# A change to a kernel

A Trainium2 kernel in raw Bass. Each change is traced through the code before it is run; then its result is given, and at the end why.

## The inputs

From the reference program:

~~~python
kernel_name = 'mk_gnn_resnorm_d4_gnn_r8_89de73'
~~~

The reference program's inputs, by name, type and shape:

~~~text
x: float32 [12500, 64]
src: int32 [200000]
dst: int32 [200000]
edge_type_33: int32 [200000]
edge_weight1: float32 [200000, 1]
L0_gnn_relation_emb: float32 [32, 64]
L1_gnn_msg_W: float32 [2, 64, 129]
L1_gnn_msg_b: float32 [2, 64]
L1_gnn_gru_Wih: float32 [2, 192, 64]
L1_gnn_gru_bih: float32 [2, 192]
L1_gnn_gru_Whh: float32 [2, 192, 64]
L1_gnn_gru_bhh: float32 [2, 192]
L2_gnn_W1_l: float32 [64, 16]
L2_gnn_b1: float32 [16]
L2_gnn_W1_r: float32 [64, 16]
L2_gnn_W2_l: float32 [16, 64]
L2_gnn_b2: float32 [64]
L2_gnn_W2_r: float32 [16, 64]
L3_gnn_W1_l: float32 [128, 64]
L3_gnn_b1: float32 [128]
L3_gnn_W1_r: float32 [128, 64]
L3_gnn_W2_l: float32 [64, 128]
L3_gnn_b2: float32 [64]
L3_gnn_W2_r: float32 [64, 128]
~~~

## The kernel

This version passes the check below. Parts that the changes do not touch are left out, as marked.

~~~python
import concourse.bass as bass
from concourse import mybir
from contextlib import ExitStack
FP32 = mybir.dt.float32
BF16 = mybir.dt.bfloat16
I32 = mybir.dt.int32
I16 = mybir.dt.int16
ALU = mybir.AluOpType
ACT = mybir.ActivationFunctionType
AX = mybir.AxisListType
P = 128
D = 64
N = 12500
NB = -(-N // P)
LAST = N - (NB - 1) * P
E = 200000
EP, EC = 125, E // 125
R = 32
G = 32
QG = G // 4
GROUPS = 52
TILES = GROUPS * G
assert TILES >= E // P + NB and GROUPS % 2 == 0
ITERS = GROUPS // 2
W = D + 2
TW = 100
C_EE, C_NE, C_A, C_PP = 96, 97, 98, 99
RW = D + 2
CH = 5
HC = 40
NCH = HC // CH
GITERS = EC // HC // 2
KB = 7
NITERS = NB // KB
# ... lines 35 to 42 left out
def build(nc, a, out):
    ctx = ExitStack()
    with ctx:
        def sb(name, shape, dt=FP32):
            return ctx.enter_context(nc.sbuf_tensor(name, shape, dt))
        def sem(name):
            return ctx.enter_context(nc.semaphore(name))
        payload = [nc.dram_tensor(f"payload_{k}", (TILES * P, 4), I32, kind="Internal").ap() for k in ("src", "dst")]
        block_rows = [nc.dram_tensor(f"block_rows_{k}", (2, TILES), I16, kind="Internal").ap() for k in ("src", "dst")]
        table_hyp = nc.dram_tensor("table_hyp", (NB * P, TW), FP32, kind="Internal").ap()
        table_lin = nc.dram_tensor("table_lin", (NB * P, D), FP32, kind="Internal").ap()
        xs = sb("xs", [P, NB, D])
        acc = sb("acc", [P, NB, W])
        tab = sb("tab", [P, NB, TW])
        rows = sb("rows", [P, 2, G, TW])
        onehot = sb("onehot", [P, 2, G, P])
        head0 = sb("head0", [P, G, TW])
        rel0 = sb("rel0", [P, G, RW])
        msg = sb("msg", [P, G, W])
# ... lines 62 to 66 left out
        rowoff = sb("rowoff", [1, 2, TILES], I16)
        degree = sb("degree", [P, NB, 2])
# ... lines 69 to 75 stand in the diff
        relT = sb("relT", [D, R])
        relblk = sb("relblk", [P, 4, RW])
# ... lines 78 to 90 left out
        flat_rows = rows[:, :, :, :].rearrange("p a b c -> p (a b c)")
        big = flat_rows[:, 0:NB * D].rearrange("p (b d) -> p b d", d=D)
        y = tab[:, :, :].rearrange("p a b -> p (a b)")[:, 0:NB * D].rearrange("p (b d) -> p b d", d=D)
# ... lines 94 to 103 stand in the diff
        start_f = flat_rows[:, 3000:3000 + CH * NB].rearrange("p (c b) -> p c b", b=NB)
        count_f = flat_rows[:, 3500:3500 + CH * NB].rearrange("p (c b) -> p c b", b=NB)
        bucket = flat_rows[:, 4000:4000 + 6 * NB].rearrange("p (k b) -> p k b", b=NB)
        bucket_i = flat_rows.bitcast(I32)[:, 4600:4600 + 2 * NB].rearrange("p (k b) -> p k b", b=NB)
# ... lines 108 to 116 stand in the diff
            at[0] += KB * width
            return v
# ... lines 119 to 145 stand in the diff
        for n in range(4):
            for m in ("blk_staged", "blk_transposed", "blk_copied", "blk_mid", "blk_mid_kept", "blk_made", "blk_act", "blk_act2", "blk_back"):
                S[m, n + 10] = sem(f"{m}_{n}")
        block = ctx.enter_context(nc.Block())
        EPB = 5
        def over(v, w):
            return v.unsqueeze(2).to_broadcast([v.shape[0], v.shape[1], w])
        def meet(eng, k):
            eng.drain().then_inc(arrived, 1)
            eng.wait_ge(arrived, EPB * k)
        def await_reg(eng, who, s, v):
# ... lines 157 to 166 stand in the diff
        slot = iter(range(SLOTS))
# ... lines 168 to 171 left out
        PA, PB, MS, EW, EO, SQ, RS = (run(n) for n in (2, 2, 2, 4, 4, 2, 2))
        OM, KC, XY, DD, DC, U1, U2, U3, A1, B1 = (run(1)[:, 0, :] for _ in range(10))
# ... lines 174 to 209 stand in the diff
                             block_rows[k].rearrange("k t -> (k t)").unsqueeze(0)).then_inc(loads, 16)
                n += 1
                sp.wait_ge(loads, n * 16)
# ... lines 213 to 223 stand in the diff
                sp.dma_start(dst.rearrange("(b p) c -> p b c", p=P), srcv).then_inc(stores, 16)
                stored += 16
                sp.wait_ge(stores, stored)
            load_rowoff(0)
            sp.wait_ge(S["q_kept", 0], NITERS)
# ... lines 229 to 231 left out
            sp.wait_ge(S["q_kept", 1], NITERS)
# ... lines 233 to 267 left out
            for l in range(2):
# ... lines 269 to 273 left out
                if l == 0:
                    sp.wait_ge(S["blk_back", 12], NITERS + 1)
                    store_table(table_lin, xs[:, :, :])
                    meet(sp, BN["c0b"])
                else:
                    sp.wait_ge(S["blk_back", 13], NITERS + 1)
                    sp.dma_start(out[0:(NB - 1) * P, :].rearrange("(b p) d -> p b d", p=P), xs[:, 0:NB - 1, :]).then_inc(stores, 16)
                    sp.dma_start(out[(NB - 1) * P:N, :], xs[0:LAST, NB - 1, :]).then_inc(stores, 16)
                    stored += 32
                    sp.wait_ge(stores, stored)
# ... lines 284 to 290 stand in the diff
                    for h in range(2):
                        await_reg(pool, "pool", S["staged", k], 2 * i + (h + 1))
# ... lines 293 to 308 stand in the diff
                        in_offset=bass.IndirectOffsetOnAxis(ap=pay[:, h, t, 0:1], axis=0)).then_inc(S["gathered", m][h], 16)
            def mix(m, g, h):
                hd, rl = head[h][:, :, 0:D], rel[h][:, :, 0:D]
# ... lines 312 to 318 stand in the diff
                    gather(m, 0, 0)
# ... lines 320 to 342 left out
            for l in range(2):
                run_pass(4 + 2 * l)
                meet(pool, BN[f"c{l}a"])
                run_pass(5 + 2 * l)
# ... lines 347 to 394 stand in the diff
                    nc.tensor.transpose(ps_sel[q % 2][:, j * P:j * P + P], onehot[:, h, 4 * q + j, :], ident[:, :])
                nc.tensor.transpose(ps_type[q % 2], type_hot[:, h, 4 * q:4 * q + 4, :].rearrange("p a b -> p (a b)"),
                                    ident[:, :]).then_inc(S["transposed", m], 1)
            def fetch(m, g, h, q):
                pe.load(regs, rowoff[0:1, 1, bass.ds(g * G + 4 * q, 4)])
                await_reg(pe, "pe", S["fetch_copied", m], g * QG + (q + 1))
                await_reg(pe, "pe", S["sel_copied", m], g * QG + (q + 1))
# ... lines 402 to 405 left out
                nc.tensor.matmul(ps_rel[q % 2][:, 0:4 * RW], type_t[:, q % 2, :],
# ... lines 407 to 413 stand in the diff
                    fetch(m, g, h, q - 1)
                fetch(m, g, h, QG - 1)
            def sum_group(m, g, h):
                hyp = m < 2
# ... lines 418 to 429 stand in the diff
                    with pe.Fori(0, ITERS - 1) as i:
# ... lines 431 to 436 left out
                    sum_group(m, GROUPS - 1, 1)
# ... lines 438 to 444 stand in the diff
            def gru(t):
                s = 10 + t
                def turn_blocks(step, h):
# ... lines 448 to 450 left out
                    for j in range(KB):
                        last = nc.tensor.transpose(bank[2 + j // 4][0:D + 3, (j % 4) * P:(j % 4) * P + P], st_xs[h][:, j, :], ident[:, :])
                    last.then_inc(S["blk_transposed", s], 1)
                def gates(step):
                    await_reg(pe, "pe", S["blk_copied", s], step + 1)
                    for j in range(KB):
                        o = bank[4 + j // 4][0:D, (j % 4) * P:(j % 4) * P + P]
                        nc.tensor.matmul(o, w_msg[:, t, :], st_uT[:, j, :], start=True, stop=False)
                        last = nc.tensor.matmul(o, w_cnt[:, t, :], st_xT[0:D + 3, j, :], start=False, stop=True)
# ... lines 460 to 477 left out
            def conv(l):
                s = 12 + l
                with pe.Fori(0, NITERS) as i:
                    await_reg(pe, "pe", S["blk_staged", s], i + 1)
                    for j in range(KB):
                        last = nc.tensor.transpose(bank[j // 4][:, (j % 4) * P:(j % 4) * P + P], st_u[:, j, :], ident[:, :])
                    last.then_inc(S["blk_transposed", s], 1)
                    await_reg(pe, "pe", S["blk_copied", s], i + 1)
                    for j in range(KB):
                        last = nc.tensor.matmul(bank[2 + j // 4][:, (j % 4) * P:(j % 4) * P + P], w_c1[:, l, :], st_uT[:, j, :],
                                                start=True, stop=True)
                    last.then_inc(S["blk_mid", s], 1)
                    await_reg(pe, "pe", S["blk_mid_kept", s], i + 1)
                    for j in range(KB):
# ... lines 492 to 498 stand in the diff
            meet(pe, BN["hop0"])
# ... lines 500 to 508 left out
            for l in range(2):
# ... lines 510 to 512 left out
                run_pass(5 + 2 * l)
# ... lines 514 to 523 stand in the diff
                    nc.scalar.activation(relblk[:, :, D + 1], relblk[:, :, D], ACT.Sqrt)
                nc.scalar.activation(stat[:, 1, :], stat[:, 0, :], ACT.Sqrt).then_inc(S["norms_done", k], 1)
# ... lines 526 to 535 stand in the diff
                    meet(act, BN[f"pass{m}"])
                    return
                act.sem_inc(S["fetch_copied", m], 2)
                def steps(g, h):
                    def copy_sel(q):
                        await_reg(act, "act", S["transposed", m], g * QG + (q + 1))
                        nc.scalar.copy(sel_t[:, q % 2, :], ps_sel[q % 2][:, :])
                        nc.scalar.copy(type_t[:, q % 2, :], ps_type[q % 2]).then_inc(S["sel_copied", m], 1)
                    def copy_fetch(q):
                        await_reg(act, "act", S["fetched", m], g * QG + (q + 1))
# ... lines 546 to 657 left out
        def _(dve):
            V = nc.vector
            def tt(o, x, y_, op, last=True):
                r = V.tensor_tensor(o, x, y_, op)
                if last:
                    dve.drain()
                return r
            def ts(o, x, c1, op1, c2=None, op2=None):
                if op2 is None:
                    V.tensor_scalar(o, x, c1, None, op1)
                else:
                    V.tensor_scalar(o, x, c1, c2, op1, op2)
                dve.drain()
            def stt(o, x, c, y_, o1, o2):
                V.scalar_tensor_tensor(out=o, in0=x, scalar=c, in1=y_, op0=o1, op1=o2)
                dve.drain()
            def recip(o, x):
                V.reciprocal(o, x)
                dve.drain()
# ... lines 677 to 730 stand in the diff
                V.tensor_copy(bucket_i[:, 0, :], bucket[:, 2, :])
# ... lines 732 to 741 left out
                for c in range(1, CH):
                    tt(start_f[:, c, :], start_f[:, c - 1, :], count_f[:, c - 1, :], ALU.add)
# ... lines 744 to 791 stand in the diff
                ts(stat[:, 1, :], stat[:, 1, :], MIN_NORM, ALU.max)
                dve.drain().then_inc(S["norms_asked", k], 1)
                dve.wait_ge(S["norms_done", k], 2)
                recip(stat[:, 3, :], stat[:, 1, :])
                tt(stat[:, 4, :], stat[:, 2, :], stat[:, 3, :], ALU.mult)
                V.tensor_copy(tab[:, :, C_NE], stat[:, 1, :])
# ... lines 798 to 809 stand in the diff
                dve.drain().then_inc(S["asked", m], 1)
# ... lines 811 to 816 left out
            def messages(m, g, h, between, meanwhile):
                t_, hd, rl, hot_ = rows[:, h, :, :], head[h], rel[h], type_hot[:, h, :, :]
# ... lines 819 to 972 left out
                V.memset(hd[:, :, D:D + 1], 1.0)
# ... lines 974 to 1000 stand in the diff
                messages(m, 2 * i + h, h, between, meanwhile)
# ... lines 1002 to 1009 stand in the diff
                    with dve.Fori(0, ITERS - 1) as i:
# ... lines 1011 to 1014 left out
                else:
                    with dve.Fori(0, ITERS) as i:
                        for h in range(2):
# ... lines 1018 to 1024 stand in the diff
                recip(stat[:, 2, :], stat[:, 2, :])
# ... lines 1026 to 1032 left out
            def layernorm(v, ask_s, done_s, done_n):
# ... lines 1034 to 1038 left out
                dve.drain().then_inc(ask_s, 1)
# ... lines 1040 to 1053 stand in the diff
            V.memset(flat_rel[:, 0:7 * P], 0.0)
            dve.drain().then_inc(cleared, 1)
# ... lines 1056 to 1161 left out
    x["iota"] = _np.tile(_np.arange(P, dtype=_np.float32), (P, 1))
# ... lines 1163 to 1173 left out
~~~

## The check

Each version is built for the chip and then run in the instruction-level simulator with its race detector on. The run must end, and the outputs must be finite and agree with the reference within bounds. A version can fail by a data race, a semaphore race, a deadlock, NaN or inf, wrong values, a read of memory that it has not written, or a refusal by the build. The simulator fills memory that was never written with NaN and refuses most reads of bytes that still belong to an earlier tile. The race detector takes semaphore waits and drains, with what follows from them, as order. Queue order serves between TensorE's matmuls and transposes, except in the row-tile case below; on another engine it does not order a compute instruction's write after an earlier compute instruction's read, whatever the distance. It also counts as data races, when nothing orders them, two engines on one PSUM bank and 32-partition quadrant, reads included; two matmuls from different row tiles of one tiling mode into one bank and quadrant; and two Pool instructions in which different Q7 cores both read or both write the same 16 partitions, the cores being counted from each operand's start partition. A wait on an engine's compute instruction covers its earlier compute instructions. Most reads of SBUF or PSUM bytes last written under another tensor's name are refused, padding included.

## Change 1, to the kernel above

~~~diff
--- before.py
+++ after.py
@@ -69,7 +69,6 @@
         stat = sb("stat", [P, 6, NB])
         iota = sb("iota", [P, P])
         ident = sb("ident", [P, P])
-        iota_bf = sb("iota_bf", [P, NB], BF16)
         before = sb("before", [P, P], BF16)
         notbefore = sb("notbefore", [P, P], BF16)
         ones_bf = sb("ones_bf", [P, P], BF16)
@@ -94,10 +93,11 @@
         flat_hot = onehot[:, :, :, :].rearrange("p a b c -> p (a b c)")
         hist = flat_hot.bitcast(BF16)[0:EP, 0:2 * HC * NB].rearrange("p (h c b) -> p h c b", h=2, b=NB)
         flat_tab = tab[:, :, :].rearrange("p a b -> p (a b)")
-        edges_in = flat_tab.bitcast(I32)[0:EP, 0:4 * EC].rearrange("p (k c) -> p k c", k=4)
-        stage = flat_rows.bitcast(I32)[0:EP, 0:2 * HC * 4].rearrange("p (h c k) -> p h c k", h=2, k=4)
-        keyf = flat_rows.bitcast(BF16)[0:EP, 800:800 + EC]
-        addr = flat_rows.bitcast(I32)[0:EP, 2100:2100 + 2 * HC].rearrange("p (h c) -> p h c", h=2)
+        edges_in = acc[:, :, :].rearrange("p a b -> p (a b)").bitcast(I32)[0:EP, 0:4 * EC].rearrange("p (k c) -> p k c", k=4)
+        later = flat_hot.bitcast(BF16)[0:EP, 2 * HC * NB:4 * HC * NB].rearrange("p (h c b) -> p h c b", h=2, b=NB)
+        stage = flat_rows.bitcast(I32)[:, 0:2 * HC * 4].rearrange("p (h c k) -> p h c k", h=2, k=4)
+        keyf = [flat_rows.bitcast(BF16)[0:EP, 800 + EC * k:800 + EC * k + EC] for k in range(2)]
+        addr = flat_rows.bitcast(I32)[:, 2100:2100 + 2 * HC].rearrange("p (h c) -> p h c", h=2)
         posf = flat_rows[0:EP, 2200:2200 + HC]
         posi = flat_rows.bitcast(I32)[0:EP, 2250:2250 + 4 * HC].rearrange("p (k c) -> p k c", k=4)
         picked = flat_rows[0:EP, 2500:2500 + CH * NB].rearrange("p (c b) -> p c b", b=NB)
@@ -108,9 +108,16 @@
         TPP = TILES // P
         tile_no = flat_rows[:, 4800:4800 + TPP]
         tile_blk = flat_rows[:, 4820:4820 + TPP]
-        tile_off = flat_rows.bitcast(I16)[:, 2 * 4840:2 * 4840 + 2 * TPP].rearrange("p (k t) -> p k t", k=2)
+        tile_off = [flat_rows.bitcast(I16)[:, 2 * (4840 + 20 * k):2 * (4840 + 20 * k) + 2 * TPP].rearrange("p (k t) -> p k t", k=2)
+                    for k in range(2)]
         tile_cmp = flat_rows[:, 4900:4900 + TPP * NB].rearrange("p (t b) -> p t b", b=NB)
-        fill = msg[:, :, :].rearrange("p a b -> p (a b)").bitcast(I32)[:, 0:G * 4].rearrange("p (t k) -> p t k", k=4)
+        flat_msg = msg[:, :, :].rearrange("p a b -> p (a b)")
+        fill = flat_msg.bitcast(I32)[:, 0:G * 4].rearrange("p (t k) -> p t k", k=4)
+        rel_sq = flat_msg[:, 512:512 + 4 * D].rearrange("p (a b) -> p a b", b=D)
+        early = head0[:, :, :].rearrange("p t c -> p (t c)")
+        key_early = early.bitcast(I32)[0:EP, 0:EC]
+        type_early = early.bitcast(BF16)[0:EP, 2 * EC:3 * EC]
+        none_early = early.bitcast(BF16)[0:EP, 3 * EC:4 * EC]
         hot = flat_hot
         def part(width, at=[0]):
             v = hot[:, at[0]:at[0] + KB * width].rearrange("p (b c) -> p b c", c=width)
@@ -119,27 +126,38 @@
         st_us, st_xs = [part(P), part(P)], [part(D + 3), part(D + 3)]
         st_uT, st_xT, st_hT, st_g, st_o = part(P), part(P), part(P), part(256), part(D)
         st_u = st_us[0]
+        HB = NB // 2
+        sq_early = flat_hot[:, 4000:4000 + HB * D].rearrange("p (b d) -> p b d", d=D)
+        q_in = [flat_hot[:, 4000:4000 + KB * P].rearrange("p (b c) -> p b c", c=P), st_u]
+        q_turned = [flat_hot[:, 5000:5000 + KB * P].rearrange("p (b c) -> p b c", c=P), st_uT]
         bank = [ctx.enter_context(nc.psum_tensor(f"bank{i}", [P, 512], FP32)) for i in range(8)]
         ps_sel, ps_rel, ps_head, ps_sum = bank[0:2], bank[2:4], bank[4:6], bank[6:8]
         ps_type = [b[:, 3 * P:4 * P] for b in ps_sum]
+        ps_iota = bank[2][:, 3 * P:4 * P]
+        ps_total = [bank[0], bank[3]]
+        ps_q = [(bank[4], bank[5], bank[6]), (bank[0], bank[1], bank[2])]
         tick = {k: sem(f"tick_{k}") for k in ("sp", "pool", "dve", "act", "pe")}
         arrived = sem("arrived")
         loads = sem("loads")
+        consts_here = sem("consts_here")
+        src_here = sem("src_here")
+        edges_here = sem("edges_here")
+        filled = sem("filled")
         stores = sem("stores")
         cleared = sem("cleared")
         x_again = sem("x_again")
         S = {}
         for k in range(2):
-            for n in ("hist_counted", "start_ready", "ranked", "rank_read", "staged", "hot_ready"):
+            for n in ("hist_counted", "count_hot", "start_ready", "ranked", "rank_read", "staged", "hot_ready"):
                 S[n, k] = sem(f"{n}_{k}")
             S["sent", k] = [sem(f"sent_{k}_{h}") for h in range(2)]
             for n in ("norms_asked", "norms_done", "q_staged", "q_transposed", "q_copied", "q_made", "q_kept"):
                 S[n, k] = sem(f"{n}_{k}")
+        loaded = [sem(f"loaded_{h}") for h in range(2)]
+        hot_made, rows_free, accumulated, scattered = (sem(x) for x in ("hot_made", "rows_free", "accumulated", "scattered"))
+        LOADED, HOT, FREE, ADDED, SUMMED = ITERS * 16, GROUPS, GROUPS + 2, GROUPS * QG + 2, GROUPS * QG
         for n in range(PASSES):
-            S["loaded", n] = [sem(f"loaded_{n}_{h}") for h in range(2)]
             S["gathered", n] = [sem(f"gathered_{n}_{h}") for h in range(2)]
-            for m in ("hot_made", "rows_free", "accumulated", "scattered"):
-                S[m, n] = sem(f"{m}_{n}")
             if n < 2:
                 for m in ("transposed", "sel_copied", "fetched", "fetch_copied", "asked", "answered", "coefficients", "mixed"):
                     S[m, n] = sem(f"{m}_{n}")
@@ -157,10 +175,9 @@
             eng.wait_ge(s, v)
             eng.sem_inc(tick[who], 1)
         pv = [p.rearrange("(g q t) k -> g q t k", q=P, t=G) for p in payload]
-        B_CONST, B_G = 1, [2, 3]
-        b_next = 4
+        b_next = 1
         BN = {}
-        for name in ("x", "prep0", "pass0", "hop0", "pass1", "hop1", "tab2", "pass2", "gru0", "pass3", "gru1",
+        for name in ("prep0", "pass0", "hop0", "pass1", "hop1", "tab2", "pass2", "gru0", "pass3", "gru1",
                      "pass4", "c0a", "pass5", "c0b", "pass6", "c1a", "pass7", "c1b"):
             BN[name] = b_next
             b_next += 1
@@ -174,36 +191,29 @@
         @block.sync
         def _(sp):
             n = 0
-            for k, name in enumerate(("src", "dst", "edge_type_33")):
-                sp.dma_start(edges_in[:, k, :], a[name]).then_inc(loads, 16)
-                n += 1
-            sp.dma_start(edges_in[:, 3, :].bitcast(FP32), a["edge_weight1"]).then_inc(loads, 16)
+            sp.dma_start(edges_in[:, 0, :], a["src"]).then_inc(src_here, 16)
             for t, name in ((iota, "iota"), (ident, "ident")):
-                sp.dma_start(t[:, :], a[name]).then_inc(loads, 16)
+                sp.dma_start(t[:, :], a[name]).then_inc(consts_here, 16)
+            for k, name in ((1, "dst"), (2, "edge_type_33")):
+                sp.dma_start(edges_in[:, k, :], a[name]).then_inc(edges_here, 16)
+            sp.dma_start(edges_in[:, 3, :].bitcast(FP32), a["edge_weight1"]).then_inc(edges_here, 16)
+            sp.wait_ge(cleared, 1)
+            with sp.Fori(0, GROUPS) as g:
+                for k in range(2):
+                    sp.dma_start(pv[k][bass.ds(g, 1)].rearrange("a q t k -> (a q) t k"), fill).then_inc(filled, 16)
+            sp.wait_ge(cleared, 2)
             sp.dma_start(relT[:, :], a["relT"]).then_inc(loads, 16)
-            n += 4
-            sp.wait_ge(cleared, 1)
             for j in range(4):
                 sp.dma_start(relblk[R * j:R * j + R, j, 0:D], a["L0_gnn_relation_emb"]).then_inc(loads, 16)
-                n += 1
-            sp.dma_start(xs[:, 0:NB - 1, :], a["x"][0:(NB - 1) * P, :].rearrange("(b p) d -> p b d", p=P)).then_inc(loads, 16)
-            sp.dma_start(xs[0:LAST, NB - 1, :], a["x"][(NB - 1) * P:N, :]).then_inc(loads, 16)
-            n += 2
-            sp.wait_ge(cleared, 2)
-            with sp.Fori(0, GROUPS) as g:
-                for k in range(2):
-                    sp.dma_start(pv[k][bass.ds(g, 1)].rearrange("a q t k -> (a q) t k"), fill).then_inc(stores, 16)
-            sp.wait_ge(stores, 2 * GROUPS * 16)
-            sp.wait_ge(loads, n * 16)
-            meet(sp, B_CONST)
-            stored = 2 * GROUPS * 16
+            sp.dma_start(tab[:, 0:NB - 1, 0:D], a["x"][0:(NB - 1) * P, :].rearrange("(b p) d -> p b d", p=P)).then_inc(loads, 16)
+            sp.dma_start(tab[0:LAST, NB - 1, 0:D], a["x"][(NB - 1) * P:N, :]).then_inc(loads, 16)
+            n += 7
+            stored = 0
             for k in range(2):
                 sp.wait_ge(S["start_ready", k], 1)
-                sp.dma_start(block_rows[k].rearrange("k (p t) -> p k t", p=P), tile_off).then_inc(stores, 16)
+                sp.dma_start(block_rows[k].rearrange("k (p t) -> p k t", p=P), tile_off[k]).then_inc(stores, 16)
                 stored += 16
-                sp.wait_ge(stores, stored)
-                meet(sp, B_G[k])
-            meet(sp, BN["x"])
+            sp.wait_ge(stores, stored)
             def load_rowoff(k):
                 nonlocal n
                 sp.dma_start(rowoff[0:1, :, :].rearrange("p k t -> p (k t)"),
@@ -213,11 +223,11 @@
             def run_pass(m, k):
                 with sp.Fori(0, ITERS) as i:
                     for h in range(2):
-                        await_reg(sp, "sp", S["rows_free", m], 2 * i + (h + 1))
+                        await_reg(sp, "sp", rows_free, 2 * i + (m * FREE + h + 1))
                         sp.dma_start(pay[:, h, :, :],
-                                     pv[k][bass.ds(2 * i + h, 1)].rearrange("a q t k -> (a q) t k")).then_inc(S["loaded", m][h], 16)
-                sp.wait_ge(S["loaded", m][1], ITERS * 16)
-                sp.wait_ge(S["loaded", m][0], ITERS * 16)
+                                     pv[k][bass.ds(2 * i + h, 1)].rearrange("a q t k -> (a q) t k")).then_inc(loaded[h], 16)
+                sp.wait_ge(loaded[1], (m + 1) * LOADED)
+                sp.wait_ge(loaded[0], (m + 1) * LOADED)
                 meet(sp, BN[f"pass{m}"])
             def store_table(dst, srcv):
                 nonlocal stored
@@ -284,7 +294,7 @@
                     meet(sp, BN["c1b"])
         @block.gpsimd
         def _(pool):
-            meet(pool, B_CONST)
+            pool.wait_ge(filled, 2 * GROUPS * 16)
             for k in range(2):
                 sent = S["sent", k]
                 with pool.Fori(0, GITERS) as i:
@@ -293,16 +303,16 @@
                         for c in range(HC):
                             pool.indirect_dma_start(
                                 out=payload[k][:, :], out_offset=bass.IndirectOffsetOnAxis(ap=addr[:, h, c:c + 1], axis=0),
-                                in_=stage[:, h, c, :], in_offset=None).then_inc(sent[h], 16)
+                                in_=stage[:, h, c, :], in_offset=None,
+                                bounds_check=TILES * P - 1, oob_is_err=False).then_inc(sent[h], 16)
+            for k in range(2):
                 for h in range(2):
-                    pool.wait_ge(sent[h], GITERS * HC * 16)
-                meet(pool, B_G[k])
-            meet(pool, BN["x"])
+                    pool.wait_ge(S["sent", k][h], GITERS * HC * 16)
             meet(pool, BN["prep0"])
             def gather(m, i, h):
                 table, width = (table_hyp, TW) if m < 2 else (table_lin, D)
-                await_reg(pool, "pool", S["loaded", m][h], 16 * i + 16)
-                await_reg(pool, "pool", S["rows_free", m], 2 * i + (h + 1))
+                await_reg(pool, "pool", loaded[h], 16 * i + (m * LOADED + 16))
+                await_reg(pool, "pool", rows_free, 2 * i + (m * FREE + h + 1))
                 for t in range(G):
                     pool.indirect_dma_start(
                         out=rows[:, h, t, 0:width], out_offset=None, in_=table[:, :],
@@ -312,7 +322,7 @@
                 await_reg(pool, "pool", S["coefficients", m], g + 1)
                 nc.gpsimd.tensor_tensor(rl, rl, over(EO[:, 3, :], D), ALU.mult).then_inc(S["mixed", m], 1)
                 await_reg(pool, "pool", S["mixed", m], 2 * g + 1)
-                await_reg(pool, "pool", S["rows_free", m], g + 3)
+                await_reg(pool, "pool", rows_free, g + (m * FREE + 3))
                 nc.gpsimd.tensor_tensor(hd, hd, rl, ALU.add).then_inc(S["mixed", m], 1)
             def run_pass(m):
                 if m < 2:
@@ -347,48 +357,66 @@
                 meet(pool, BN[f"c{l}b"])
         @block.tensor
         def _(pe):
-            meet(pe, B_CONST)
-            for k in range(2):
-                totals = bank[0]
-                def count(h, first):
-                    for c in range(NCH):
-                        last = nc.tensor.matmul(totals[:, 0:CH * NB], ones_bf[0:EP, :],
-                                                hist[:, h, c * CH:c * CH + CH, :].rearrange("p c b -> p (c b)"),
-                                                start=first and c == 0, stop=False, skip_group_check=True)
-                    last.then_inc(S["hist_counted", k], 1)
-                for h in range(2):
-                    pe.wait_ge(S["hot_ready", k], h + 1)
-                    count(h, h == 0)
-                with pe.Fori(0, GITERS - 1) as i:
-                    for h in range(2):
-                        await_reg(pe, "pe", S["hot_ready", k], 2 * i + (h + 3))
-                        count(h, False)
-                place = bank[1]
+            def count(k, hot_, h, first):
+                for c in range(NCH):
+                    last = nc.tensor.matmul(ps_total[k][:, 0:CH * NB], ones_bf[0:EP, :],
+                                            hot_[:, h, c * CH:c * CH + CH, :].rearrange("p c b -> p (c b)"),
+                                            start=first and c == 0, stop=False, skip_group_check=True)
+                last.then_inc(S["hist_counted", k], 1)
+            place = bank[1]
+            def place_from_start(k):
                 pe.wait_ge(S["start_ready", k], 1)
                 nc.tensor.matmul(place[0:EP, 0:CH * NB], ident[:, 0:EP], start_f.rearrange("p c b -> p (c b)"),
                                  start=True, stop=False, skip_group_check=True)
-                with pe.Fori(0, GITERS) as i:
-                    for h in range(2):
-                        await_reg(pe, "pe", S["hot_ready", k], 2 * i + (h + 1 + 2 * GITERS))
-                        for c in range(NCH):
-                            hot_c = hist[:, h, c * CH:c * CH + CH, :].rearrange("p c b -> p (c b)")
-                            nc.tensor.matmul(place[0:EP, 0:CH * NB], before[0:EP, 0:EP], hot_c,
-                                             start=False, stop=False, skip_group_check=True).then_inc(S["ranked", k], 1)
-                            await_reg(pe, "pe", S["rank_read", k], (2 * i + h) * NCH + (c + 1))
-                            nc.tensor.matmul(place[0:EP, 0:CH * NB], notbefore[0:EP, 0:EP], hot_c,
-                                             start=False, stop=False, skip_group_check=True)
-                meet(pe, B_G[k])
-            meet(pe, BN["x"])
+            def rank(k, i, h):
+                await_reg(pe, "pe", S["hot_ready", k], 2 * i + (h + 1))
+                for c in range(NCH):
+                    hot_c = hist[:, h, c * CH:c * CH + CH, :].rearrange("p c b -> p (c b)")
+                    nc.tensor.matmul(place[0:EP, 0:CH * NB], before[0:EP, 0:EP], hot_c,
+                                     start=False, stop=False, skip_group_check=True).then_inc(S["ranked", k], 1)
+                    await_reg(pe, "pe", S["rank_read", k], (2 * i + h) * NCH + (c + 1))
+                    nc.tensor.matmul(place[0:EP, 0:CH * NB], notbefore[0:EP, 0:EP], hot_c,
+                                     start=False, stop=False, skip_group_check=True)
+            def q_step(k, i):
+                one, two, made = ps_q[k]
+                await_reg(pe, "pe", S["q_staged", k], i + 1)
+                for j in range(KB):
+                    last = nc.tensor.transpose((one, two)[j // 4][0:D, (j % 4) * P:(j % 4) * P + P], q_in[k][:, j, 0:D], ident[:, :])
+                last.then_inc(S["q_transposed", k], 1)
+                await_reg(pe, "pe", S["q_copied", k], i + 1)
+                for j in range(KB):
+                    last = nc.tensor.matmul(made[:, j * R:j * R + R], q_turned[k][0:D, j, :], relT[:, :], start=True, stop=True)
+                last.then_inc(S["q_made", k], 1)
             def make_q(k):
                 with pe.Fori(0, NITERS) as i:
-                    await_reg(pe, "pe", S["q_staged", k], i + 1)
-                    for j in range(KB):
-                        last = nc.tensor.transpose(bank[j // 4][0:D, (j % 4) * P:(j % 4) * P + P], st_u[:, j, 0:D], ident[:, :])
-                    last.then_inc(S["q_transposed", k], 1)
-                    await_reg(pe, "pe", S["q_copied", k], i + 1)
-                    for j in range(KB):
-                        last = nc.tensor.matmul(bank[2][:, j * R:j * R + R], st_uT[0:D, j, :], relT[:, :], start=True, stop=True)
-                    last.then_inc(S["q_made", k], 1)
+                    q_step(k, i)
+            for h in range(2):
+                pe.wait_ge(S["count_hot", 0], h + 1)
+                count(0, hist, h, h == 0)
+            with pe.Fori(0, GITERS - 1) as i:
+                for h in range(2):
+                    await_reg(pe, "pe", S["count_hot", 0], 2 * i + (h + 3))
+                    count(0, hist, h, False)
+            place_from_start(0)
+            for h in range(2):
+                rank(0, 0, h)
+                pe.wait_ge(S["count_hot", 1], h + 1)
+                count(1, later, h, h == 0)
+            with pe.Fori(1, GITERS) as i:
+                for h in range(2):
+                    rank(0, i, h)
+                    await_reg(pe, "pe", S["count_hot", 1], 2 * i + (h + 1))
+                    count(1, later, h, False)
+            place_from_start(1)
+            for h in range(2):
+                rank(1, 0, h)
+            with pe.Fori(1, NITERS + 1) as i:
+                for h in range(2):
+                    rank(1, i, h)
+                q_step(0, i - 1)
+            with pe.Fori(NITERS + 1, GITERS) as i:
+                for h in range(2):
+                    rank(1, i, h)
             regs = [pe.alloc_register(f"head_block_{j}") for j in range(4)]
             def turn(m, g, h, q):
                 for j in range(4):
@@ -407,7 +435,7 @@
                                  relblk[:, :, :].rearrange("p a b -> p (a b)"),
                                  start=True, stop=True).then_inc(S["fetched", m], 1)
             def fetch_group(m, g, h):
-                await_reg(pe, "pe", S["hot_made", m], g + 1)
+                await_reg(pe, "pe", hot_made, g + (m * HOT + 1))
                 turn(m, g, h, 0)
                 for q in range(1, QG):
                     turn(m, g, h, q)
@@ -418,12 +446,12 @@
                 if hyp:
                     await_reg(pe, "pe", S["answered", m], 5 * g + 5)
                 for q in range(QG):
-                    await_reg(pe, "pe", S["accumulated", m], g * QG + (q + 1))
+                    await_reg(pe, "pe", accumulated, g * QG + (m * ADDED + q + 1))
                     for j in range(4):
                         t = 4 * q + j
                         mv = head[h][:, t, 0:W] if hyp else rows[:, h, t, 0:W]
                         last = nc.tensor.matmul(ps_sum[q % 2][:, j * W:j * W + W], onehot[:, h, t, :], mv, start=True, stop=True)
-                    last.then_inc(S["scattered", m], 1)
+                    last.then_inc(scattered, 1)
             def run_pass(m):
                 if m < 2:
                     fetch_group(m, 0, 0)
@@ -438,7 +466,7 @@
                 else:
                     with pe.Fori(0, ITERS) as i:
                         for h in range(2):
-                            await_reg(pe, "pe", S["hot_made", m], 2 * i + (h + 1))
+                            await_reg(pe, "pe", hot_made, 2 * i + (m * HOT + h + 1))
                             await_reg(pe, "pe", S["gathered", m][h], (i + 1) * (G * 16))
                             sum_group(m, 2 * i + h, h)
                 meet(pe, BN[f"pass{m}"])
@@ -492,7 +520,6 @@
                         last = nc.tensor.matmul(bank[4 + j // 4][:, (j % 4) * P:(j % 4) * P + P], st_hT[:, j, :], w_c2[:, l, :],
                                                 start=True, stop=True)
                     last.then_inc(S["blk_made", s], 1)
-            make_q(0)
             meet(pe, BN["prep0"])
             run_pass(0)
             make_q(1)
@@ -514,10 +541,6 @@
                 meet(pe, BN[f"c{l}b"])
         @block.scalar
         def _(act):
-            meet(act, B_CONST)
-            for k in range(2):
-                meet(act, B_G[k])
-            meet(act, BN["x"])
             def norms(k):
                 act.wait_ge(S["norms_asked", k], 1)
                 if k == 0:
@@ -526,10 +549,11 @@
                 act.wait_ge(S["norms_asked", k], 2)
                 nc.scalar.activation(stat[:, 2, :], stat[:, 1, :], ACT.Tanh).then_inc(S["norms_done", k], 1)
             def make_q(k):
+                one, two, _ = ps_q[k]
                 with act.Fori(0, NITERS) as i:
                     await_reg(act, "act", S["q_transposed", k], i + 1)
-                    nc.scalar.copy(st_uT[0:D, 0:4, :], bank[0][0:D, :].rearrange("p (b c) -> p b c", c=P))
-                    nc.scalar.copy(st_uT[0:D, 4:KB, :], bank[1][0:D, 0:(KB - 4) * P].rearrange("p (b c) -> p b c", c=P)
+                    nc.scalar.copy(q_turned[k][0:D, 0:4, :], one[0:D, :].rearrange("p (b c) -> p b c", c=P))
+                    nc.scalar.copy(q_turned[k][0:D, 4:KB, :], two[0:D, 0:(KB - 4) * P].rearrange("p (b c) -> p b c", c=P)
                                    ).then_inc(S["q_copied", k], 1)
             def run_pass(m):
                 if m >= 2:
@@ -677,54 +701,40 @@
             def rsum(o, x):
                 V.reduce_sum(o, x, axis=AX.X)
                 dve.drain()
-            for t in (relblk,):
-                V.memset(t[:], 0.0)
-            V.memset(xs[64:128, NB - 1, :], 0.0)
-            dve.drain().then_inc(cleared, 1)
             V.memset(fill[:, :, 0:1], 0)
             V.memset(fill[:, :, 1:2], -1)
             V.memset(fill[:, :, 2:3], 1)
             V.memset(fill[:, :, 3:4], 0)
             dve.drain().then_inc(cleared, 1)
+            V.memset(relblk[:], 0.0)
+            V.memset(tab[64:128, NB - 1, 0:D], 0.0)
             V.memset(ones_bf[:, :], 1.0)
-            dve.drain()
-            meet(dve, B_CONST)
-            V.tensor_copy(iota_bf[:, :], iota[:, 0:NB])
+            V.memset(stage, 0)
+            dve.drain().then_inc(cleared, 1)
+            dve.wait_ge(consts_here, 32)
+            V.tensor_copy(ps_iota, iota[:, :])
             tt(start_f.rearrange("p c b -> p (c b)")[:, 0:P], ident[:, :], iota[:, :], ALU.mult)
             rsum(stat[:, 0, 0:1], start_f.rearrange("p c b -> p (c b)")[:, 0:P])
             V.tensor_scalar(before[:, :], iota[:, :], stat[:, 0, 0:1], None, ALU.is_gt)
             V.tensor_scalar(notbefore[:, :], iota[:, :], stat[:, 0, 0:1], None, ALU.is_le)
+            V.tensor_scalar(start_f.rearrange("p c b -> p (c b)")[:, 0:2 * HC], iota[:, 0:2 * HC], 0.0, float(TILES * P), ALU.mult, ALU.add)
             V.tensor_scalar(bucket[:, 0, 0:1], stat[:, 0, 0:1], float(TPP), None, ALU.mult)
-            TY = keyf
-            V.tensor_copy(TY, edges_in[:, 2, :])
             dve.drain()
+            V.tensor_scalar(addr.rearrange("p h c -> p (h c)"), start_f.rearrange("p c b -> p (c b)")[:, 0:2 * HC], stat[:, 0, 0:1], None, ALU.add)
             V.tensor_scalar(tile_no, iota[:, 0:TPP], bucket[:, 0, 0:1], None, ALU.add)
-            ty0 = hist[:, 0, :, :].rearrange("p c b -> p (c b)")[:, 0:EC]
-            ts(ty0, TY, 0.0, ALU.is_equal)
-            stt(TY, ty0, float(R), TY, ALU.mult, ALU.add)
-            V.tensor_copy(edges_in[:, 2, :], TY)
+            dve.drain()
             V.tensor_copy(stat[:, 5, 0:TPP], tile_no)
-            dve.drain()
-            def make_hist(h, c0):
-                V.tensor_tensor(hist[:, h, :, :], over(keyf[:, bass.ds(c0, HC)], NB),
-                                iota_bf[0:EP, :].unsqueeze(1).to_broadcast([EP, HC, NB]), ALU.is_equal)
-            for k in range(2):
-                key = edges_in[:, k, :]
-                tmpi = flat_rows.bitcast(I32)[0:EP, 2500:2500 + EC]
-                V.tensor_scalar(tmpi, key, 7, None, ALU.arith_shift_right)
-                dve.drain()
-                V.tensor_copy(keyf, tmpi)
-                dve.drain()
-                for h in range(2):
-                    make_hist(h, h * HC)
-                    dve.drain().then_inc(S["hot_ready", k], 1)
-                with dve.Fori(0, GITERS - 1) as i:
-                    for h in range(2):
-                        await_reg(dve, "dve", S["hist_counted", k], 2 * i + (h + 1))
-                        make_hist(h, i * (2 * HC) + (h + 2) * HC)
-                        dve.drain().then_inc(S["hot_ready", k], 1)
+            def make_hist(k, hot_, h, c0):
+                V.tensor_tensor(hot_[:, h, :, :], over(keyf[k][:, bass.ds(c0, HC)], NB),
+                                ps_iota[0:EP, 0:NB].unsqueeze(1).to_broadcast([EP, HC, NB]), ALU.is_equal)
+            def make_key(k):
+                V.tensor_scalar(key_early, edges_in[:, k, :], 7, None, ALU.arith_shift_right)
+                dve.drain()
+                V.tensor_copy(keyf[k], key_early)
+                dve.drain()
+            def starts(k):
                 dve.wait_ge(S["hist_counted", k], 2 * GITERS)
-                V.tensor_copy(count_f.rearrange("p c b -> p (c b)"), bank[0][:, 0:CH * NB])
+                V.tensor_copy(count_f.rearrange("p c b -> p (c b)"), ps_total[k][:, 0:CH * NB])
                 dve.drain()
                 rsum(bucket[:, 1, :], count_f.rearrange("p c b -> p b c"))
                 ts(bucket[:, 2, :], bucket[:, 1, :], float(P - 1), ALU.add)
@@ -744,48 +754,73 @@
                 tt(tile_cmp, over(stat[:, 5, 0:TPP], NB), bucket[:, 4, :].unsqueeze(1).to_broadcast([P, TPP, NB]), ALU.is_ge)
                 rsum(tile_blk, tile_cmp)
                 ts(tile_blk, tile_blk, float(NB - 1), ALU.min)
-                V.tensor_scalar(tile_off[:, 0, :], tile_blk, float(W), None, ALU.mult)
-                V.tensor_scalar(tile_off[:, 1, :], tile_blk, float(TW), None, ALU.mult)
+                V.tensor_scalar(tile_off[k][:, 0, :], tile_blk, float(W), None, ALU.mult)
+                V.tensor_scalar(tile_off[k][:, 1, :], tile_blk, float(TW), None, ALU.mult)
                 dve.drain().then_inc(S["start_ready", k], 1)
-                with dve.Fori(0, GITERS) as i:
-                    for h in range(2):
-                        c0 = i * (2 * HC) + h * HC
-                        make_hist(h, c0)
-                        dve.drain().then_inc(S["hot_ready", k], 1)
-                        await_reg(dve, "dve", S["sent", k][h], i * (HC * 16))
-                        V.tensor_copy(stage[:, h, :, 0], edges_in[:, 1 - k, bass.ds(c0, HC)])
-                        V.tensor_scalar(stage[:, h, :, 1], edges_in[:, k, bass.ds(c0, HC)], P - 1, None, ALU.bitwise_and)
-                        V.tensor_copy(stage[:, h, :, 2], edges_in[:, 2, bass.ds(c0, HC)])
-                        V.tensor_copy(stage[:, h, :, 3].bitcast(FP32), edges_in[:, 3, bass.ds(c0, HC)].bitcast(FP32))
-                        dve.drain()
-                        for c in range(NCH):
-                            await_reg(dve, "dve", S["ranked", k], (2 * i + h) * NCH + (c + 1))
-                            V.tensor_tensor(picked, bank[1][0:EP, 0:CH * NB].rearrange("p (c b) -> p c b", b=NB),
-                                            hist[:, h, c * CH:c * CH + CH, :], ALU.mult).then_inc(S["rank_read", k], 1)
-                            dve.drain()
-                            rsum(posf[:, c * CH:c * CH + CH], picked)
-                        V.tensor_copy(posi[:, 0, :], posf)
-                        dve.drain()
-                        V.tensor_scalar(posi[:, 1, :], posi[:, 0, :], P - 1, 5, ALU.bitwise_and, ALU.logical_shift_left)
-                        V.tensor_scalar(posi[:, 2, :], posi[:, 0, :], 7, G - 1, ALU.arith_shift_right, ALU.bitwise_and)
-                        V.tensor_scalar(posi[:, 3, :], posi[:, 0, :], -(P * G), None, ALU.bitwise_and)
-                        dve.drain()
-                        V.tensor_tensor(posi[:, 1, :], posi[:, 1, :], posi[:, 2, :], ALU.bitwise_or)
-                        dve.drain()
-                        V.tensor_tensor(addr[:, h, :], posi[:, 1, :], posi[:, 3, :], ALU.bitwise_or)
-                        dve.drain().then_inc(S["staged", k], 1)
-                meet(dve, B_G[k])
-            tt(big[:, 0:4, :], relblk[:, :, 0:D], relblk[:, :, 0:D], ALU.mult)
-            rsum(relblk[:, :, D], big[:, 0:4, :])
-            V.tensor_copy(tab[:, :, 0:D], xs[:, :, :])
-            V.memset(msg[:, :, D:W], 1.0)
-            V.memset(rows[:, :, :, D:W], 1.0)
-            meet(dve, BN["x"])
+            def rank(k, i, h):
+                c0 = i * (2 * HC) + h * HC
+                make_hist(k, hist, h, c0)
+                dve.drain().then_inc(S["hot_ready", k], 1)
+                await_reg(dve, "dve", S["sent", k][h], i * (HC * 16))
+                V.tensor_copy(stage[0:EP, h, :, 0], edges_in[:, 1 - k, bass.ds(c0, HC)])
+                V.tensor_scalar(stage[0:EP, h, :, 1], edges_in[:, k, bass.ds(c0, HC)], P - 1, None, ALU.bitwise_and)
+                V.tensor_copy(stage[0:EP, h, :, 2], edges_in[:, 2, bass.ds(c0, HC)])
+                V.tensor_copy(stage[0:EP, h, :, 3].bitcast(FP32), edges_in[:, 3, bass.ds(c0, HC)].bitcast(FP32))
+                dve.drain()
+                for c in range(NCH):
+                    await_reg(dve, "dve", S["ranked", k], (2 * i + h) * NCH + (c + 1))
+                    V.tensor_tensor(picked, bank[1][0:EP, 0:CH * NB].rearrange("p (c b) -> p c b", b=NB),
+                                    hist[:, h, c * CH:c * CH + CH, :], ALU.mult).then_inc(S["rank_read", k], 1)
+                    dve.drain()
+                    rsum(posf[:, c * CH:c * CH + CH], picked)
+                V.tensor_copy(posi[:, 0, :], posf)
+                dve.drain()
+                V.tensor_scalar(posi[:, 1, :], posi[:, 0, :], P - 1, 5, ALU.bitwise_and, ALU.logical_shift_left)
+                V.tensor_scalar(posi[:, 2, :], posi[:, 0, :], 7, G - 1, ALU.arith_shift_right, ALU.bitwise_and)
+                V.tensor_scalar(posi[:, 3, :], posi[:, 0, :], -(P * G), None, ALU.bitwise_and)
+                dve.drain()
+                V.tensor_tensor(posi[:, 1, :], posi[:, 1, :], posi[:, 2, :], ALU.bitwise_or)
+                dve.drain()
+                V.tensor_tensor(addr[0:EP, h, :], posi[:, 1, :], posi[:, 3, :], ALU.bitwise_or)
+                dve.drain().then_inc(S["staged", k], 1)
+            dve.wait_ge(src_here, 16)
+            make_key(0)
+            for h in range(2):
+                make_hist(0, hist, h, h * HC)
+                dve.drain().then_inc(S["count_hot", 0], 1)
+            dve.wait_ge(edges_here, 48)
+            V.tensor_copy(type_early, edges_in[:, 2, :])
+            dve.drain()
+            ts(none_early, type_early, 0.0, ALU.is_equal)
+            stt(type_early, none_early, float(R), type_early, ALU.mult, ALU.add)
+            V.tensor_copy(edges_in[:, 2, :], type_early)
+            make_key(1)
+            with dve.Fori(0, GITERS - 1) as i:
+                for h in range(2):
+                    await_reg(dve, "dve", S["hist_counted", 0], 2 * i + (h + 1))
+                    make_hist(0, hist, h, i * (2 * HC) + (h + 2) * HC)
+                    dve.drain().then_inc(S["count_hot", 0], 1)
+            starts(0)
+            for h in range(2):
+                rank(0, 0, h)
+                make_hist(1, later, h, h * HC)
+                dve.drain().then_inc(S["count_hot", 1], 1)
+            with dve.Fori(1, GITERS) as i:
+                for h in range(2):
+                    rank(0, i, h)
+                    await_reg(dve, "dve", S["hist_counted", 1], 2 * i + (h - 1))
+                    make_hist(1, later, h, i * (2 * HC) + h * HC)
+                    dve.drain().then_inc(S["count_hot", 1], 1)
+            starts(1)
             def squares(v, o):
                 tt(big, v, v, ALU.mult)
                 rsum(o, big)
-            def prepare(k):
-                squares(tab[:, :, 0:D], tab[:, :, C_EE])
+            def squares_early(v, o):
+                for b in range(0, NB, HB):
+                    tt(sq_early, v[:, b:b + HB, :], v[:, b:b + HB, :], ALU.mult)
+                    rsum(o[:, b:b + HB], sq_early)
+            def prepare(k, sq):
+                sq(tab[:, :, 0:D], tab[:, :, C_EE])
                 V.tensor_copy(stat[:, 0, :], tab[:, :, C_EE])
                 dve.drain().then_inc(S["norms_asked", k], 1)
                 dve.wait_ge(S["norms_done", k], 1)
@@ -798,12 +833,29 @@
                 V.tensor_copy(tab[:, :, C_A], stat[:, 4, :])
                 tt(stat[:, 3, :], stat[:, 4, :], stat[:, 4, :], ALU.mult)
                 tt(tab[:, :, C_PP], stat[:, 3, :], stat[:, 0, :], ALU.mult)
+            def q_step(k, i):
+                V.tensor_copy(q_in[k][:, :, 0:D], tab[:, bass.ds(i * KB, KB), 0:D])
+                dve.drain().then_inc(S["q_staged", k], 1)
+                await_reg(dve, "dve", S["q_made", k], i + 1)
+                V.tensor_copy(tab[:, bass.ds(i * KB, KB), D:D + R], ps_q[k][2][:, 0:KB * R].rearrange("p (b c) -> p b c", c=R))
+                dve.drain().then_inc(S["q_kept", k], 1)
+            def make_q(k):
                 with dve.Fori(0, NITERS) as i:
-                    V.tensor_copy(st_u[:, :, 0:D], tab[:, bass.ds(i * KB, KB), 0:D])
-                    dve.drain().then_inc(S["q_staged", k], 1)
-                    await_reg(dve, "dve", S["q_made", k], i + 1)
-                    V.tensor_copy(tab[:, bass.ds(i * KB, KB), D:D + R], bank[2][:, 0:KB * R].rearrange("p (b c) -> p b c", c=R))
-                    dve.drain().then_inc(S["q_kept", k], 1)
+                    q_step(k, i)
+            for h in range(2):
+                dve.wait_ge(S["sent", 0][h], GITERS * HC * 16)
+                rank(1, 0, h)
+            dve.wait_ge(loads, 7 * 16)
+            tt(rel_sq, relblk[:, :, 0:D], relblk[:, :, 0:D], ALU.mult)
+            rsum(relblk[:, :, D], rel_sq)
+            prepare(0, squares_early)
+            with dve.Fori(1, NITERS + 1) as i:
+                for h in range(2):
+                    rank(1, i, h)
+                q_step(0, i - 1)
+            with dve.Fori(NITERS + 1, GITERS) as i:
+                for h in range(2):
+                    rank(1, i, h)
             regs = [dve.alloc_register(f"sum_block_{j}") for j in range(16)]
             flat_acc = acc[:, :, :].rearrange("p a b -> p (a b)")
             def ask(m):
@@ -974,27 +1026,27 @@
                 V.tensor_copy(hd[:, :, D + 1], pay[:, h, :, 3].bitcast(FP32))
                 level()
                 TT(hd[:, :, 0:D], hd[:, :, 0:D], t_[:, :, 0:D], ADD)
-                dve.drain().then_inc(S["rows_free", m], 1)
+                dve.drain().then_inc(rows_free, 1)
             def make_hot(m, i, h):
-                await_reg(dve, "dve", S["loaded", m][h], 16 * i + 16)
+                await_reg(dve, "dve", loaded[h], 16 * i + (m * LOADED + 16))
                 V.tensor_tensor(onehot[:, h, :, :], over(pay[:, h, :, 1], P),
                                 iota[:, :].unsqueeze(1).to_broadcast([P, G, P]), ALU.is_equal)
                 if m < 2:
                     V.tensor_tensor(type_hot[:, h, :, :], over(pay[:, h, :, 2], R),
                                     iota[:, 1:R + 1].unsqueeze(1).to_broadcast([P, G, R]), ALU.is_equal)
-                dve.drain().then_inc(S["hot_made", m], 1)
+                dve.drain().then_inc(hot_made, 1)
             def add_sums(m, g):
                 for q in range(QG):
                     if q % 4 == 0:
                         dve.load(regs, rowoff[0:1, 0, bass.ds(g * G + 4 * q, 16)])
-                    await_reg(dve, "dve", S["scattered", m], g * QG + (q + 1))
+                    await_reg(dve, "dve", scattered, g * QG + (m * SUMMED + q + 1))
                     for j in range(4):
                         b = dve.snap(regs[4 * (q % 4) + j], min_val=0, max_val=(NB - 1) * W)
                         V.tensor_tensor(flat_acc[:, bass.ds(b, W)], flat_acc[:, bass.ds(b, W)],
                                         ps_sum[q % 2][:, j * W:j * W + W], ALU.add)
                         if j < 3:
                             dve.drain()
-                    dve.drain().then_inc(S["accumulated", m], 1)
+                    dve.drain().then_inc(accumulated, 1)
             def hyp_group(m, i, h, between, meanwhile):
                 await_reg(dve, "dve", S["gathered", m][h], (i + 1) * (G * 16))
                 await_reg(dve, "dve", S["fetch_copied", m], (2 * i + h) * QG + (QG + 2))
@@ -1002,8 +1054,8 @@
             def run_pass(m):
                 V.memset(acc[:, :, :], 0.0)
                 dve.drain()
-                dve.sem_inc(S["rows_free", m], 2)
-                dve.sem_inc(S["accumulated", m], 2)
+                dve.sem_inc(rows_free, 2)
+                dve.sem_inc(accumulated, 2)
                 if m < 2:
                     make_hot(m, 0, 0)
                     hyp_group(m, 0, 0, lambda: None, lambda: make_hot(m, 0, 1))
@@ -1018,7 +1070,7 @@
                             make_hot(m, i, h)
                             await_reg(dve, "dve", S["gathered", m][h], (i + 1) * (G * 16))
                             add_sums(m, 2 * i + h)
-                            dve.sem_inc(S["rows_free", m], 1)
+                            dve.sem_inc(rows_free, 1)
                 meet(dve, BN[f"pass{m}"])
             def hop(k, n0):
                 ts(stat[:, 2, :], acc[:, :, D], 1.0, ALU.max)
@@ -1040,14 +1092,14 @@
                 dve.wait_ge(done_s, done_n)
                 recip(stat[:, 1, :], stat[:, 1, :])
                 tt(xs[:, :, :], v, over(stat[:, 1, :], D), ALU.mult)
-            prepare(0)
             meet(dve, BN["prep0"])
             run_pass(0)
             V.tensor_copy(degree[:, :, :], acc[:, :, D:W])
             hop(0, 3)
             V.tensor_copy(tab[:, :, 0:D], acc[:, :, 0:D])
             dve.drain()
-            prepare(1)
+            prepare(1, squares)
+            make_q(1)
             meet(dve, BN["hop0"])
             run_pass(1)
             V.memset(xs[64:128, NB - 1, :], 0.0)
~~~

### Trace

1. The hunks, in order.
   - `iota_bf` goes. `edges_in` moves to `acc`. `later`, two `keyf`, two `tile_off`, `rel_sq`, `key_early`, `type_early` and `none_early` appear as views of `onehot`, `rows`, `msg` and `head0`. `stage` and `addr` grow to 128 partitions.
   - New views `sq_early`, `q_in`, `q_turned`; PSUM views `ps_iota` (bank 2), `ps_total` (banks 0, 3), `ps_q`.
   - Semaphores: `consts_here`, `src_here`, `edges_here`, `filled`, `count_hot` are new. `loaded`, `hot_made`, `rows_free`, `accumulated`, `scattered` become one for all passes, with offsets.
   - Barriers `B_CONST`, `B_G` and `x` go.
   - Sync: loads reordered, x goes into `tab`, waits on `loads` and `stores` removed.
   - Pool: waits `filled`; scatter gets `bounds_check`.
   - PE and Vector: ranking, counting for dst and the first q steps are interleaved; pass waits get offsets; Activation's `make_q` uses `ps_q` and `q_turned`.

2. Spaces in `rows` (6400 words). `stage` 0–320, `keyf` 400–1200 and 1200–2000, `addr` 2100–2180, `posf` 2200–2240, `posi` 2250–2410, `picked` 2500–2990, `start_f` to 3490, `count_f` to 3990, `bucket` to 4588, `bucket_i` to 4796, `tile_off` 4840–4853 and 4860–4873, `tile_cmp` 4900–6174. No overlap. `acc` holds 98·66 = 6468 words against 6400. `head0` holds 3200: 1600 + 800 + 800, exactly full. `fill` is words 0–128 of `msg`, `rel_sq` 512–768.

3. `onehot` (8192 words): `hist` 0–3920, `later` 3920–7840, `sq_early` 4000–7136, `q_in[0]` 4000–4896, `q_turned[0]` 5000–5896. Can `sq_early` overwrite `later` while PE reads it? `starts(1)` begins with `dve.wait_ge(S["hist_counted", k], 2 * GITERS)`, that is 40, after the last count. Closed by that wait.

4. Shared pass semaphores. Per pass `rows_free` gains 2 + 52 = 54 = `FREE`; `accumulated` gains 2 + 52·8 = 418 = `ADDED`; `scattered` 416 = `SUMMED`; `hot_made` 52; each `loaded[h]` 26·16 = 416 = `LOADED`. First trip of pass 1: Sync waits `rows_free` 55, reached only by the pass's own `sem_inc(rows_free, 2)`. Last trip: i=25, h=1 waits 54+52 = 106, within 108. Vector alone increments it. `loaded[h]` at i=25 of pass 1: 400+416+16 = 832 = 2·416. All agree.

5. Ranking handshakes, `GITERS` = 1600/40/2 = 20. `make_hist(1, later, h, …)` waits `hist_counted` 2i+h−1: trip 1, h=0 waits 1, the first count; trip 19, h=1 waits 38, count (18,1). Right. Can `hist` half 1 be rewritten in `rank(1,0,1)` while PE still runs the last `notbefore` of `rank(0,19,1)`? In `rank(1,0,0)` Vector waits `ranked` for k=1, a later PE increment, which covers it. PE and Vector take the same order: rank, count, then `place_from_start(1)`, rank, q step over trips 1–14, then 15–19. No cycle appears.

6. PSUM. Vector reads `ps_iota` in bank 2 while PE writes banks 0, 1, 3 and then 4–6. `starts(0)` reads bank 0 after counting; `starts(1)` reads bank 3 after 40 counts. `make_hist` has one PSUM and one SBUF input, which satisfies the rule the Trainium skill gives on PSUM (at most one tensor input from PSUM on Vector). Bank 1 is restarted by `place_from_start(1)` only after the last `rank_read`. Clean.

7. New 128-partition scatter. `addr` is preset to 212992 + p on all partitions; rows 125–127 stay above `bounds_check` 212991 and are dropped, with `oob_is_err=False`. `stage` is zeroed by `V.memset(stage, 0)` before. Before `rank(1,0,h)` Vector waits `sent[0][h]` in full. Payload fills are ordered by Pool's `filled` wait of 1664, the total of 104 DMAs.

8. Constants. `consts_here` 32, `src_here` 16 and `edges_here` 48 are each the full total, so no subset of DMAs can satisfy them. PE reads `ident` after `start_ready`, which follows `consts_here`. `ones_bf` precedes `count_hot`. These close.

9. Is `loads` equally sound? Before, Sync waited `loads` at `n * 16` and then met `B_CONST`, so all loads had landed before `load_rowoff`. Both are removed. Now Sync issues relT, four relblk and two x DMAs, seven in all, total 112, without waiting. It goes on with `sp.wait_ge(S["start_ready", k], 1)` for k = 0, 1, two `block_rows` stores, `sp.wait_ge(stores, stored)` at 32, and `load_rowoff(0)`, whose DMA also does `.then_inc(loads, 16)`.

10. The consumer is Vector's `dve.wait_ge(loads, 7 * 16)`. It comes after `starts(1)`, which increments `start_ready` 1, and after two `rank(1, 0, h)`. So `load_rowoff(0)` is released by an increment that precedes Vector's wait. Does anything hold it until Vector has passed that wait? `sp.wait_ge(S["q_kept", 0], NITERS)` would, but it stands after `load_rowoff(0)`. The wait inside `load_rowoff`, `sp.wait_ge(loads, n * 16)` with n = 8, follows its own DMA.

11. Could the seven DMAs be proven finished before the rowoff DMA is issued? They share Sync's queue, but the Trainium skill's DMA page says completion is not FIFO per issuing engine, and that two in-flight DMAs sharing a semaphore can meet a wait early because a later one's increments fill the count. The `stores` wait counts only the two stores' increments. So 112 can be made of six loads plus rowoff's 16, or of mixed per-engine increments.

12. What rests on this wait, among others: `tt(rel_sq, relblk[:, :, 0:D], relblk[:, :, 0:D], ALU.mult)`, `prepare(0, squares_early)` on `tab[:, :, 0:D]` and PE's matmuls with `relT` in `q_step(0, i - 1)`, behind the relblk, x and relT DMAs. In simulated time Vector's many ranking operations probably let all eight finish first, so values are likely right; the missing order remains for the detector.

13. Remaining: the removed memsets of `msg` and `rows` columns D:W. `rows` was overwritten by the 100-wide gathers of pass 0 anyway, and `hd` gets D and D+1 in `messages`; any other reader of `msg` lies in left-out lines.

14. Forecast: the counts, banks and overlays close. The one fault is the `loads` wait at 112, which the unordered rowoff increment can help meet, on every schedule as far as order goes. The expected report is a semaphore race; a data race on `tab` ranks second.

Verdict before the run: it fails with a semaphore race (chance of passing: 14 in 100).

### Result

The version failed with a semaphore race.

~~~text
SemaphoreRace: DVE (I-10573) waits for semaphore $106 loads >= 112, which can be met by SP (I-73) (incremented it to 16), SP (I-74) (incremented it to 32), SP (I-75) (incremented it to 48), SP (I-76) (incremented it to 64), SP (I-77) (incremented it to 80), SP (I-78) (incremented it to 96), SP (I-79) (incremented it to 112) and also by SP (I-73) (incremented it to 16), SP (I-74) (incremented it to 32), SP (I-75) (incremented it to 48), SP (I-76) (incremented it to 64), SP (I-77) (incremented it to 80), SP (I-78) (incremented it to 96), SP (I-85) (incremented it to 128): on hardware the wait may pass after either.
~~~

## Trying a fix

Steps 9 to 11 found it. DVE's wait on `loads` >= 112 counts SP I-73 to I-79, the seven loads; I-85 is the rowoff DMA, able to replace I-79. A repair must order rowoff's increment after all seven; Sync waiting just before `load_rowoff(0)` does so.

~~~diff
--- before.py
+++ after.py
@@ -215,4 +215,5 @@
                 stored += 16
             sp.wait_ge(stores, stored)
+            sp.wait_ge(loads, n * 16)
             def load_rowoff(k):
                 nonlocal n
~~~

At the new wait n is 7, so Sync holds until 112, the full total of issued loads. Rowoff's increment then follows every increment that Vector's wait counts. The seven DMAs depend only on the two `cleared` increments already passed, so no cycle arises. The later wait at 128 is unchanged. The remaining risk is a second fault hidden behind this one, above all in the left-out readers of `msg`, `rows` and `xs`. Chance of passing: 84 in 100.

The patched version passed the check.

The run confirms that the semaphore race is gone and that no other fault shows in the check; the patched version was not run on a chip. The patch cures the fault: the rowoff increment now follows all seven that Vector's wait counts. The try says that a repair must order it so, which is too strict: ordering it after Vector's wait, or giving the rowoff loads a semaphore of their own, would also remove this race. It gives up only the overlap of the `load_rowoff(0)` DMA with any of those seven loads still in flight. The forecast's worry about left-out readers of `msg`, `rows` and `xs` did not show.

## Why change 1 failed

The deciding rule is on the Trainium skill's DMA page: two DMAs in flight on one semaphore can meet a wait early. Where a wait has still to prove DMAs complete, an increment that it does not count is safe only when it is ordered after the wait or after the counted increments. Before the change, `sp.wait_ge(loads, n * 16)` ahead of `meet(sp, B_CONST)` closed the batch before any rowoff load. After the change the rowoff increment is ordered after neither, so it can stand in for I-79 in Vector's wait.

The trace in hindsight. The forecast was right. Steps 9 to 11 decided it: the eighth DMA on `loads` is released by `start_ready` before Vector's wait.

Step 13 left `msg` columns D:W open, resting on left-out lines. The patched version leaves those lines unchanged and passes, so the check found no fault there. The data race on `tab` that step 14 ranked second was not reported; it would rest on the same wait, which the repair makes sound.

To carry over. When a change removes a wait or barrier that closed a batch of DMAs, check every later DMA that increments the same semaphore. If its increment is ordered neither after the consumer's wait on the batch total nor after the batch's own increments, the total no longer proves that the batch has landed.
